# A change to a kernel

A Trainium2 kernel in Tile for eight cores. Each change is traced through the code before it is run; then its result is given, and at the end why.

## The inputs

From the reference program:

~~~python
kernel_name = 'mk_seq_preln_d1_jaxref_r8_8a84ef'
~~~

The reference program's inputs, by name, type and shape, before any split over the cores:

~~~text
L0_attn_x: bfloat16 [8, 512, 128]
L0_attn_W_qkv: bfloat16 [384, 128]
L0_attn_b_qkv: bfloat16 [384]
L0_attn_W_proj: bfloat16 [128, 128]
L0_attn_b_proj: bfloat16 [128]
L0_ffn_Wg: bfloat16 [128, 8]
L0_ffn_alpha: bfloat16 [8]
L0_ffn_ln_w: bfloat16 [8, 128]
L0_ffn_ln_b: bfloat16 [8, 128]
L0_ffn_fc1_w: bfloat16 [8, 128, 512]
L0_ffn_fc1_b: bfloat16 [8, 512]
L0_ffn_fc2_w: bfloat16 [8, 512, 128]
L0_ffn_fc2_b: bfloat16 [8, 128]
~~~

## The kernel

This version passes the check below.

~~~python
from concourse import mybir, bass
F32 = mybir.dt.float32
BF = mybir.dt.bfloat16
ALU = mybir.AluOpType
ACTF = mybir.ActivationFunctionType
ENG = mybir.EngineType
EPS = 1e-5
RLO, RHI = 1e-36, 1e25
Q = 32
def input_shard_spec():
    return {"L0_attn_x": (("core_a", "core_b", "hbm"), None, None)}
def kernel(tc, ins, outs):
    nc = tc.nc
    out = outs[0]
    x_d = ins["L0_attn_x"]
    with (
        tc.sbuf_pool(name="const", bufs=1) as cp,
        tc.sbuf_pool(name="work", bufs=2) as wp,
        tc.sbuf_pool(name="pp", bufs=8) as ppool,
        tc.psum_pool(name="ps", bufs=2) as ps,
        tc.manual_schedule(engines={ENG.PE, ENG.Activation, ENG.DVE, ENG.Pool, ENG.SP}),
    ):
        x_sb = cp.tile([128, 4, 128], BF, name="x_sb")
        xv = x_d[0, :, :].rearrange("(i p) c -> p i c", p=128)
        wq_nat = cp.tile([128, 3, 128], BF, name="wq_nat")
        bqk = cp.tile([128, 3], BF, name="bqk")
        wp_nat = cp.tile([128, 128], BF, name="wp_nat")
        bv_b = cp.tile([128, 128], BF, name="bv_b")
        bp_b = cp.tile([128, 128], BF, name="bp_b")
        al_b = cp.tile([128, 8], BF, name="al_b")
        lnw = cp.tile([128, 8], BF, name="lnw")
        lnb = cp.tile([128, 8], BF, name="lnb")
        wg_sb = cp.tile([128, 8], BF, name="wg_sb")
        fc1n = cp.tile([128, 8, 512], BF, name="fc1n")
        fcb = [cp.tile([128, 512], BF, name=f"fcb{z}") for z in range(3)]
        fc2w = cp.tile([128, 8, 4, 128], BF, name="fc2w")
        fc2b = cp.tile([128, 128], BF, name="fc2b")
        cbp = [cp.tile([128, 128], BF, name=f"cbp{z}") for z in range(4)]
        dum = cp.tile([128, 512], BF, name="dum")
        nc.vector.memset(dum[:], 0.0)
        def load_fcb(e):
            nc.sync.dma_start(out=fcb[e % 3][127:128, :], in_=ins["L0_ffn_fc1_b"][e : e + 1, :])
        for z in range(3):
            nc.vector.memset(fcb[z][:], 0.0)
        with nc.allow_non_contiguous_dma(reason="small vectors"):
            nc.sync.dma_start(out=x_sb[:, 0:2, :], in_=xv[:, 0:2, :])
            nc.scalar.dma_start(
                out=wq_nat[:],
                in_=ins["L0_attn_W_qkv"][:, :].rearrange("(a p) c -> p a c", p=128),
            )
            nc.sync.dma_start(out=x_sb[:, 2:4, :], in_=xv[:, 2:4, :])
            nc.scalar.dma_start(
                out=bqk[:], in_=ins["L0_attn_b_qkv"][:].rearrange("(a p) -> p a", p=128)
            )
            nc.sync.dma_start(
                out=bv_b[:],
                in_=ins["L0_attn_b_qkv"][256:384].unsqueeze(0).broadcast_to([128, 128]),
            )
            nc.sync.dma_start(out=lnw[:], in_=ins["L0_ffn_ln_w"][:, :].rearrange("e c -> c e"))
            nc.sync.dma_start(out=lnb[:], in_=ins["L0_ffn_ln_b"][:, :].rearrange("e c -> c e"))
            nc.sync.dma_start(out=wp_nat[:], in_=ins["L0_attn_W_proj"][:, :])
            nc.sync.dma_start(
                out=bp_b[:], in_=ins["L0_attn_b_proj"][:].unsqueeze(0).broadcast_to([128, 128])
            )
            nc.sync.dma_start(out=wg_sb[:], in_=ins["L0_ffn_Wg"][:, :])
            for z in range(3):
                load_fcb(z)
            for h in range(2):
                nc.sync.dma_start(
                    out=fc1n[:, 4 * h : 4 * h + 4, :],
                    in_=ins["L0_ffn_fc1_w"][4 * h : 4 * h + 4, :, :].rearrange("e c f -> c e f"),
                )
            nc.sync.dma_start(
                out=al_b[:], in_=ins["L0_ffn_alpha"][:].unsqueeze(0).broadcast_to([128, 8])
            )
            for h in range(4):
                nc.sync.dma_start(
                    out=fc2w[:, 2 * h : 2 * h + 2, :, :],
                    in_=ins["L0_ffn_fc2_w"][2 * h : 2 * h + 2, :, :].rearrange(
                        "e (j p) h -> p e j h", p=128
                    ),
                )
        nc.scalar.preload_act_table(ACTF.Exp)
        ident = cp.tile([128, 128], BF, name="ident")
        nc.gpsimd.memset(ident[:], 0.0)
        nc.gpsimd.affine_select(
            out=ident[:], in_=ident[:], compare_op=ALU.not_equal, fill=1.0, base=0,
            pattern=[[-1, 128]], channel_multiplier=1,
        )
        m8c = cp.tile([128, 8, 2], BF, name="m8c")
        nc.gpsimd.memset(m8c[:], 1.0)
        nc.gpsimd.affine_select(
            out=m8c[:], in_=m8c[:], compare_op=ALU.is_ge, fill=0.0, base=0,
            pattern=[[-8, 8], [-64, 2]], channel_multiplier=1,
        )
        nc.gpsimd.affine_select(
            out=m8c[:], in_=m8c[:], compare_op=ALU.is_ge, fill=0.0, base=7,
            pattern=[[8, 8], [64, 2]], channel_multiplier=-1,
        )
        nhalf = cp.tile([128, 4], F32, name="nhalf")
        nc.gpsimd.memset(nhalf[:], -0.5)
        m8s = cp.tile([128, 8], F32, name="m8s")
        nc.vector.reduce_sum(m8s[:], m8c[:], axis=mybir.AxisListType.X)
        m8 = cp.tile([128, 8, 128], BF, name="m8")
        nc.vector.tensor_copy(m8[:], m8s[:].unsqueeze(2).broadcast_to([128, 8, 128]))
        ffn_on = []
        def misc(shape, dt, nm):
            if ffn_on and nm in ("cT_ps", "fb_ps"):
                return ps.tile(shape, dt, name=nm, tag="o", bufs=1)
            return ps.tile(shape, dt, name=nm, tag="m", bufs=3)
        o_t = {}
        cur = [0, False]
        def new_o(i):
            o_t[i] = ps.tile([128, 512], F32, name="o_ps", tag="o", bufs=1)
            cur[0] = i
        def warm(n, cols=368):
            for _ in range(n):
                nc.tensor.matmul(
                    o_t[cur[0]][:, 144 : 144 + cols], dum[:, 0:128], dum[:, 0:cols],
                    start=not cur[1], stop=not cur[1], skip_group_check=True,
                )
        wT = cp.tile([128, 3, 128], BF, name="wT")
        pT = cp.tile([128, 128], BF, name="pT")
        xnT = cp.tile([128, 4, 128], BF, name="xnT")
        kT = cp.tile([128, 4, 128], BF, name="kT")
        qm = cp.tile([128, 4, 8, 128], BF, name="qm")
        vx = cp.tile([128, 4, 16, 9], BF, name="vx")
        xb = cp.tile([128, 4, 128], F32, name="xb")
        st1 = cp.tile([128, 4, 6], F32, name="st1")
        mv1 = cp.tile([128, 4, 2], F32, name="mv1")
        ve1 = cp.tile([128, 4], F32, name="ve1")
        rs1 = cp.tile([128, 4], F32, name="rs1")
        xn_t, xT_t, qk_t, v_t, qT_t = {}, {}, {}, {}, {}
        def w_transposes():
            wT_ps = misc([128, 3, 128], BF, "wT_ps")
            for a in range(3):
                nc.tensor.transpose(wT_ps[:, a, :], wq_nat[:, a, :], ident[:])
            nc.scalar.copy(wT[:], wT_ps[:])
        def stats_a(i, n=1):
            for k in range(i, i + n):
                nc.vector.bn_stats(st1[:, k, :], x_sb[:, k, :])
        def stats_b(i, n=1):
            stats_c(i, n)
            stats_d(i, n)
            stats_e(i, n)
        def stats_c(i, n=1):
            for k in range(i, i + n):
                nc.vector.bn_aggr(mv1[:, k, :], st1[:, k, :])
        def stats_d(i, n=1):
            nc.vector.tensor_scalar_add(ve1[:, i : i + n], mv1[:, i : i + n, 1], EPS)
        def stats_e(i, n=1):
            nc.gpsimd.tensor_tensor(
                out=rs1[:, i : i + n], in0=ve1[:, i : i + n], in1=nhalf[:, 0:n], op=ALU.pow
            )
        def f_xn(i):
            xn = wp.tile([128, 128], BF, name="xn")
            nc.vector.tensor_scalar(
                out=xn[:], in0=x_sb[:, i, :], scalar1=mv1[:, i, 0:1], scalar2=rs1[:, i : i + 1],
                op0=ALU.subtract, op1=ALU.mult,
            )
            xn_t[i] = xn
        def f_T(i):
            xT_ps = misc([128, 128], BF, "xT_ps")
            nc.tensor.transpose(xT_ps[:], xn_t[i][:], ident[:])
            xT_t[i] = xT_ps
        def f_Tc(i, eng=None):
            if eng is nc.scalar:
                nc.scalar.copy(xnT[:, i, :], xT_t[i][:])
            else:
                nc.vector.tensor_copy(xnT[:, i, :], xT_t[i][:])
        def f_qk(i):
            q_ps = misc([128, 128], F32, "q_ps")
            nc.tensor.matmul(q_ps[:], wT[:, 0, :], xnT[:, i, :])
            k_ps = misc([128, 128], F32, "k_ps")
            nc.tensor.matmul(k_ps[:], wT[:, 1, :], xnT[:, i, :])
            qk_t[i] = (q_ps, k_ps)
        def f_v(i):
            v_ps = misc([128, 128], F32, "v_ps")
            nc.tensor.matmul(v_ps[:], xnT[:, i, :], wT[:, 2, :])
            v_t[i] = v_ps
        def f_kc(i, eng=None):
            if eng is nc.scalar:
                nc.scalar.activation(kT[:, i, :], qk_t[i][1][:], ACTF.Identity, bias=bqk[:, 1:2])
            else:
                nc.vector.tensor_scalar(
                    out=kT[:, i, :], in0=qk_t[i][1][:], scalar1=bqk[:, 1:2], scalar2=None,
                    op0=ALU.add,
                )
        def f_qc(i):
            qT = wp.tile([128, 128], BF, name="qT")
            nc.vector.tensor_scalar(
                out=qT[:], in0=qk_t[i][0][:], scalar1=bqk[:, 0:1], scalar2=None, op0=ALU.add,
            )
            qT_t[i] = qT
        def f_qm(i, a):
            nc.vector.tensor_tensor(
                out=qm[:, i, 4 * a : 4 * a + 4, :],
                in0=qT_t[i][:].unsqueeze(1).broadcast_to([128, 4, 128]),
                in1=m8[:, 4 * a : 4 * a + 4, :], op=ALU.mult,
            )
        def f_vc(i):
            nc.vector.tensor_tensor(
                out=vx[:, i, :, 0:8], in0=v_t[i][:].rearrange("p (h d) -> p h d", h=16),
                in1=bv_b[:].rearrange("p (h d) -> p h d", h=16), op=ALU.add,
            )
        d0 = cp.tile([128, 128], BF, name="d0")
        me = cp.tile([128, 8, 128], BF, name="me")
        iota8 = cp.tile([128, 8], F32, name="iota8")
        wgp = cp.tile([128, 8], BF, name="wgp")
        w1 = cp.tile([128, 8, 512], BF, name="w1")
        def prep_pad():
            nc.gpsimd.memset(ones[:], 1.0)
            nc.gpsimd.memset(fc2b[:], 0.0)
            for z in range(4):
                nc.gpsimd.memset(cbp[z][:], 0.0)
        def prep_pool():
            nc.gpsimd.affine_select(
                out=d0[:], in_=ident[:], compare_op=ALU.is_gt, fill=-1.0, base=127,
                pattern=[[0, 128]], channel_multiplier=-1,
            )
            nc.gpsimd.memset(d0[:, 127:128], 0.0)
            nc.gpsimd.iota(
                iota8[:], pattern=[[1, 8]], base=0, channel_multiplier=0,
                allow_small_or_imprecise_dtypes=True,
            )
        def load_fc2b():
            nc.sync.dma_start(out=fc2b[0:8, :], in_=ins["L0_ffn_fc2_b"][:, :])
        def prep_me(e, n):
            nc.gpsimd.tensor_tensor(
                out=me[:, e : e + n, :], in0=d0[:].unsqueeze(1).broadcast_to([128, n, 128]),
                in1=lnw[:, e : e + n].unsqueeze(2).broadcast_to([128, n, 128]), op=ALU.mult,
            )
            nc.gpsimd.tensor_copy(me[:, e : e + n, 127:128], lnb[:, e : e + n].unsqueeze(2))
        def prep_xb(i):
            nc.gpsimd.tensor_tensor(out=xb[:, i, :], in0=x_sb[:, i, :], in1=bp_b[:], op=ALU.add)
        s_small, w1_t = {}, {}
        def small_pe():
            pT_ps = misc([128, 128], BF, "pT_ps")
            nc.tensor.transpose(pT_ps[:], wp_nat[:], ident[:])
            wgp_ps = misc([128, 8], F32, "wgp_ps")
            nc.tensor.matmul(wgp_ps[:], d0[:], wg_sb[:])
            s_small[0] = (pT_ps, wgp_ps)
        def small_dve():
            pT_ps, wgp_ps = s_small[0]
            nc.vector.tensor_copy(pT[:], pT_ps[:])
            nc.vector.tensor_copy(wgp[:], wgp_ps[:])
        def prep_pe(e):
            w1_ps = misc([128, 512], F32, "w1_ps")
            nc.tensor.matmul(w1_ps[:], me[:, e, :], fc1n[:, e, :])
            w1_t[e] = w1_ps
        def prep_dve(e):
            nc.vector.tensor_tensor(
                out=w1[:, e, :], in0=w1_t[e][:], in1=fcb[e % 3][:], op=ALU.add,
            )
            if e + 3 < 8:
                load_fcb(e + 3)
        hT = cp.tile([128, 4, 128], BF, name="hT")
        acc = cp.tile([128, 4, 128], F32, name="acc")
        comb = cp.tile([128, 4, 8], F32, name="comb")
        PAIRS = []
        for i in range(4):
            PAIRS.append((i, i))
            PAIRS += [(i, j) for j in range(i)]
        NP = len(PAIRS)
        s_t, p_t = {}, {}
        pv_n = [0] * 4
        def qk(k):
            p, a = divmod(k, 2)
            i, j = PAIRS[p]
            s_ps = ps.tile([128, 2, 4, 128], F32, name="s_ps", tag="s", bufs=2)
            for g in range(2):
                nc.tensor.matmul(
                    s_ps[:, g, :, :], kT[64 * g : 64 * g + 64, j, :],
                    qm[64 * g : 64 * g + 64, i, 4 * a : 4 * a + 4, :],
                    tile_position=(64 * g, 0),
                )
            s_t[p, a] = s_ps
        def ex(k):
            p, a = divmod(k, 2)
            i, j = PAIRS[p]
            p_sb = ppool.tile([128, 8, 128], BF, name="p_sb")
            nc.scalar.activation(
                p_sb[:], s_t.pop((p, a))[:].rearrange("p a b t -> p (a b) t"), ACTF.Exp,
                scale=8 ** -0.5,
            )
            if i == j:
                nc.gpsimd.affine_select(
                    out=p_sb[:], in_=p_sb[:], compare_op=ALU.is_ge, fill=0.0, base=0,
                    pattern=[[0, 8], [1, 128]], channel_multiplier=-1,
                )
            p_t[p, a] = p_sb
        def pv(k):
            p, a = divmod(k, 2)
            i, j = PAIRS[p]
            done = pv_n[i]
            pv_n[i] += 1
            if done == 0 and i > 0:
                new_o(i)
            cur[1] = True
            p_sb = p_t.pop((p, a))
            for n in range(8):
                h = (n // 4) * 8 + a * 4 + n % 4
                nc.tensor.matmul(
                    o_t[i][:, 9 * h : 9 * h + 9], p_sb[:, n, :], vx[:, j, h, :],
                    start=(done == 0 and n == 0), stop=(done == 2 * i + 1 and n == 7),
                    skip_group_check=True,
                )
        on_t, oT_t, oTs_t, pr_t, x1_t, mv_t, ab_t, rr_t, h_t, hT_t = ({} for _ in range(10))
        lg_t, c_t, cb_t, cTp_t, cT_t, fb_t, th_t = ({} for _ in range(7))
        chk = cp.tile([128, 4, 17], F32, name="chk")
        ones = cp.tile([128, Q], BF, name="ones")
        rd_t, st_t, dl_t, ix_t = {}, {}, {}, {}
        def o_view(i):
            return o_t[i][:, 0:144].rearrange("p (h d) -> p h d", h=16)
        def rden(i):
            rd_t[i] = chk[:, i, 0:16]
            nc.vector.reciprocal(rd_t[i], o_view(i)[:, :, 8])
        def on_dve(i):
            on_t[i] = wp.tile([128, 16, 8], BF, name="on")
            nc.vector.tensor_tensor(
                out=on_t[i][:], in0=o_view(i)[:, :, 0:8],
                in1=rd_t[i].unsqueeze(2).broadcast_to([128, 16, 8]), op=ALU.mult,
            )
        def oT_pe(i):
            oT_t[i] = misc([128, 128], BF, "oT_ps")
            nc.tensor.transpose(oT_t[i][:], on_t[i][:].rearrange("p h d -> p (h d)"), ident[:])
        def oT_dve(i):
            oTs_t[i] = wp.tile([128, 128], BF, name="oT")
            nc.vector.tensor_copy(oTs_t[i][:], oT_t[i][:])
        def pr_pe(i):
            pr_t[i] = misc([128, 128], F32, "pr_ps")
            nc.tensor.matmul(pr_t[i][:], oTs_t[i][:], pT[:])
        def x1a(i):
            x1_t[i] = wp.tile([128, 128], F32, name="x1", bufs=4)
            nc.vector.tensor_tensor(out=x1_t[i][:], in0=pr_t[i][:], in1=xb[:, i, :], op=ALU.add)
        def x1b(i):
            st_t[i] = wp.tile([128, 6], F32, name="st")
            nc.vector.bn_stats(st_t[i][:], x1_t[i][:])
        def x1c(i):
            mv_t[i] = wp.tile([128, 2], F32, name="mv", bufs=4)
            nc.vector.bn_aggr(mv_t[i][:], st_t[i][:])
        def rr_pool(i):
            ab = wp.tile([128, 2], F32, name="ab", bufs=4)
            nc.gpsimd.tensor_scalar(
                out=ab[:, 0:1], in0=mv_t[i][:, 1:2], scalar1=1.0 + EPS, scalar2=EPS * EPS,
                op0=ALU.mult, op1=ALU.add,
            )
            nc.gpsimd.tensor_scalar_add(ab[:, 1:2], mv_t[i][:, 1:2], EPS)
            ab_t[i] = ab
            rr_t[i] = wp.tile([128, 2], F32, name="rr", bufs=4)
            nc.gpsimd.tensor_tensor(out=rr_t[i][:], in0=ab[:], in1=nhalf[:, 0:2], op=ALU.pow)
        def h_dve(i):
            h_sb = wp.tile([128, 128], BF, name="h_sb")
            nc.vector.tensor_scalar(
                out=h_sb[:], in0=x1_t[i][:], scalar1=mv_t[i][:, 0:1], scalar2=rr_t[i][:, 0:1],
                op0=ALU.subtract, op1=ALU.mult,
            )
            nc.vector.memset(h_sb[:, 127:128], 1.0)
            h_t[i] = h_sb
        def hT_pe(i):
            hT_t[i] = misc([128, 128], BF, "hT_ps")
            nc.tensor.transpose(hT_t[i][:], h_t[i][:], ident[:])
        def hT_dve(i):
            nc.vector.tensor_copy(hT[:, i, :], hT_t[i][:])
        def lg_pe(i):
            lg_t[i] = misc([128, 8], F32, "lg_ps")
            nc.tensor.matmul(lg_t[i][:], hT[:, i, :], wgp[:])
        rat_t = {}
        def rat_pool(i):
            rr = rr_t[i]
            rat_t[i] = wp.tile([128, 1], F32, name="rat", bufs=4)
            nc.gpsimd.tensor_scalar(
                out=rat_t[i][:], in0=rr[:, 1:2], scalar1=rr[:, 0:1], scalar2=ab_t[i][:, 0:1],
                op0=ALU.mult, op1=ALU.mult,
            )
        def chk_pool(i):
            nc.gpsimd.tensor_copy(chk[:, i, 16:17], mv_t[i][:, 1:2])
        chk_b = cp.tile([128, 68], BF, name="chk_b")
        flag = cp.tile([Q, 1], F32, name="flag")
        flags = cp.tile([Q, 8, 1], F32, name="flags")
        bad_i = cp.tile([Q, 1], mybir.dt.int32, name="bad_i")
        chk_t = {}
        def chk_all_pool():
            cl = cp.tile([128, 68], F32, name="cl")
            cv = chk[:].rearrange("p i c -> p (i c)")
            nc.gpsimd.tensor_scalar(
                out=cl[:], in0=cv, scalar1=RLO, scalar2=RHI, op0=ALU.max, op1=ALU.min
            )
            chk_t[1] = (cl, cv)
        def chk_eq_dve():
            cl, cv = chk_t[1]
            nc.vector.tensor_tensor(out=chk_b[:], in0=cl[:], in1=cv, op=ALU.is_equal)
        def chk_pe():
            chk_t[0] = misc([Q, 68], F32, "fb_ps")
            nc.tensor.matmul(chk_t[0][:], ones[:], chk_b[:])
        def chk_dve():
            cnt = cp.tile([Q, 1], F32, name="cnt")
            nc.vector.reduce_sum(cnt[:], chk_t[0][:], axis=mybir.AxisListType.X)
            nc.vector.tensor_scalar(
                out=flag[:], in0=cnt[:], scalar1=128 * 68 - 0.5, scalar2=None, op0=ALU.is_lt
            )
        def bad_dve():
            nc.vector.reduce_max(bad_i[:], flags[:, :, 0], axis=mybir.AxisListType.X)
        def gate_dve(i):
            m8v = wp.tile([128, 8], F32, name="m8v")
            nc.vector.max(m8v[:], lg_t[i][:])
            ix_t[i] = wp.tile([128, 8], mybir.dt.uint32, name="ix", bufs=4)
            nc.vector.max_index(ix_t[i][:], m8v[:], lg_t[i][:])
            dl_t[i] = wp.tile([128, 1], F32, name="dl", bufs=4)
            nc.vector.scalar_tensor_tensor(
                out=dl_t[i][:], in0=m8v[:, 0:1], scalar=m8v[:, 1:2], in1=rat_t[i][:],
                op0=ALU.subtract, op1=ALU.mult,
            )
        def comb_a(i):
            th = wp.tile([128, 1], F32, name="th")
            nc.scalar.activation(th[:], dl_t[i][:], ACTF.Tanh, scale=0.5)
            th_t[i] = th
        def comb_p(i):
            th = th_t[i]
            ixf = wp.tile([128, 2], F32, name="ixf")
            nc.gpsimd.tensor_copy(ixf[:], ix_t[i][:, 0:2])
            ww = wp.tile([128, 2], F32, name="ww")
            nc.gpsimd.tensor_scalar(
                out=ww[:, 0:1], in0=th[:], scalar1=0.5, scalar2=0.5, op0=ALU.mult, op1=ALU.add
            )
            nc.gpsimd.tensor_scalar(
                out=ww[:, 1:2], in0=th[:], scalar1=-0.5, scalar2=0.5, op0=ALU.mult, op1=ALU.add
            )
            c1 = wp.tile([128, 8], F32, name="c1")
            c2 = wp.tile([128, 8], F32, name="c2")
            nc.gpsimd.tensor_scalar(
                out=c1[:], in0=iota8[:], scalar1=ixf[:, 0:1], scalar2=ww[:, 0:1],
                op0=ALU.is_equal, op1=ALU.mult,
            )
            nc.gpsimd.tensor_scalar(
                out=c2[:], in0=iota8[:], scalar1=ixf[:, 1:2], scalar2=ww[:, 1:2],
                op0=ALU.is_equal, op1=ALU.mult,
            )
            nc.gpsimd.tensor_tensor(out=c1[:], in0=c1[:], in1=c2[:], op=ALU.add)
            nc.gpsimd.tensor_tensor(out=comb[:, i, :], in0=c1[:], in1=al_b[:], op=ALU.mult)
            nc.gpsimd.tensor_copy(cbp[i][:, 0:8], comb[:, i, :])
        def cT_pe(i):
            cTp_t[i] = misc([128, 128], BF, "cT_ps")
            nc.tensor.transpose(cTp_t[i][:], cbp[i][:], ident[:])
        def cT_dve(i):
            cT_t[i] = wp.tile([128, 128], BF, name="cT")
            nc.vector.tensor_copy(cT_t[i][:], cTp_t[i][:])
        def fb_pe(i):
            fb_t[i] = misc([128, 128], F32, "fb_ps")
            nc.tensor.matmul(fb_t[i][:], cT_t[i][:], fc2b[:])
        acc2 = cp.tile([128, 4, 128], F32, name="acc2")
        def fb_dve(i):
            nc.vector.tensor_tensor(
                out=acc2[:, i, :], in0=fb_t[i][:], in1=acc2[:, i, :], op=ALU.add,
            )
        mine = cp.tile([128, 4, 128], BF, name="mine")
        every = cp.tile([Q, 4, 8, 128 // Q, 128], BF, name="every")
        hp_t, a_t, y_t = {}, {}, {}
        def fc1(n):
            i, ep = divmod(n, 4)
            h_ps = ps.tile([128, 2, 4, 128], F32, name="h_ps", tag="s", bufs=2)
            for e2 in range(2):
                for j in range(4):
                    nc.tensor.matmul(
                        h_ps[:, e2, j, :], w1[:, 2 * ep + e2, 128 * j : 128 * j + 128],
                        hT[:, i, :],
                    )
            hp_t[n] = h_ps
        def gelu(n):
            a_sb = wp.tile([128, 2, 4, 128], BF, name="a_sb", bufs=3)
            h_ps = hp_t.pop(n)
            for lo, hi in [(0, 1), (1, 2)] if n == 15 else [(0, 2)]:
                nc.scalar.activation(
                    a_sb[:, lo:hi, :, :].rearrange("p a b t -> p (a b t)"),
                    h_ps[:, lo:hi, :, :].rearrange("p a b t -> p (a b t)"),
                    ACTF.Gelu_apprx_tanh,
                )
            a_t[n] = a_sb
        def fc2(n):
            i, ep = divmod(n, 4)
            a_sb = a_t.pop(n)
            for e2 in range(2):
                if e2 == 0 or n == 15:
                    y_ps = misc([128, 2, 128], F32, "y_ps")
                for j in range(4):
                    nc.tensor.matmul(
                        y_ps[:, e2, :], a_sb[:, e2, j, :], fc2w[:, 2 * ep + e2, j, :],
                        start=(j == 0), stop=(j == 3),
                    )
                y_t[n, e2] = y_ps
        def ffn_acc(n):
            i, ep = divmod(n, 4)
            c = [comb[:, i, e : e + 1] for e in (2 * ep, 2 * ep + 1)]
            y = [y_t.pop((n, e2))[:, e2, :] for e2 in range(2)]
            a0, a1 = acc[:, i, :], acc2[:, i, :]
            nc.vector.scalar_tensor_tensor(
                out=a0, in0=y[0], scalar=c[0], in1=x1_t[i][:] if ep == 0 else a0,
                op0=ALU.mult, op1=ALU.add,
            )
            if ep == 0:
                nc.vector.tensor_scalar(
                    out=a1, in0=y[1], scalar1=c[1], scalar2=None, op0=ALU.mult,
                )
            else:
                nc.vector.scalar_tensor_tensor(
                    out=a1, in0=y[1], scalar=c[1], in1=a1, op0=ALU.mult, op1=ALU.add,
                )
            if ep == 3:
                nc.vector.tensor_tensor(out=mine[:, i, :], in0=a0, in1=a1, op=ALU.add)
        new_o(0)
        warm(8)
        w_transposes()
        stats_a(0, 2)
        stats_c(0, 2)
        stats_d(0)
        stats_d(1)
        stats_e(0)
        stats_e(1)
        nc.gpsimd.memset(vx[:, :, :, 8:9], 1.0)
        prep_pool()
        f_xn(0)
        stats_a(2)
        f_xn(1)
        stats_a(3)
        stats_c(2, 2)
        stats_d(2, 2)
        stats_e(2, 2)
        warm(4, 128)
        f_T(0)
        f_T(1)
        f_Tc(0, nc.scalar)
        f_qk(0)
        f_qc(0)
        f_Tc(1)
        f_kc(0, nc.scalar)
        f_qm(0, 0)
        f_qm(0, 1)
        prep_me(0, 4)
        f_qk(1)
        warm(2, 256)
        qk(0)
        f_qc(1)
        f_kc(1)
        qk(1)
        f_qm(1, 0)
        f_qm(1, 1)
        f_v(0)
        f_xn(2)
        warm(2)
        NB = lambda f, *a: (lambda: f(*a))
        PE = {
            0: [NB(f_T, 2), NB(f_v, 1), NB(warm, 2)],
            1: [NB(f_qk, 2), NB(warm, 1)],
            2: [NB(small_pe), NB(warm, 2)],
            3: [NB(f_v, 2)],
            4: [NB(prep_pe, 0), NB(oT_pe, 0)],
            5: [NB(f_T, 3), NB(warm, 1, 128)],
            6: [NB(f_qk, 3), NB(prep_pe, 1), NB(warm, 1, 128)],
            7: [NB(pr_pe, 0), NB(f_v, 3)],
            8: [NB(prep_pe, 2), NB(oT_pe, 1)],
            9: [NB(prep_pe, 3)],
            10: [NB(pr_pe, 1), NB(warm, 1, 256)],
            11: [NB(prep_pe, 4)],
            12: [NB(hT_pe, 0), NB(prep_pe, 5), NB(warm, 1, 256)],
            13: [NB(lg_pe, 0)],
            14: [NB(prep_pe, 6), NB(oT_pe, 2)],
            15: [NB(pr_pe, 2), NB(warm, 1, 256)],
            16: [NB(hT_pe, 1), NB(warm, 1, 256)],
            17: [NB(lg_pe, 1), NB(prep_pe, 7)],
            18: [NB(hT_pe, 2), NB(warm, 1)],
            19: [NB(lg_pe, 2)],
        }
        DV = {
            0: [NB(f_Tc, 2), NB(f_vc, 0)],
            1: [NB(f_qc, 2), NB(f_kc, 2), NB(f_qm, 2, 0), NB(f_vc, 1)],
            2: [NB(f_qm, 2, 1), NB(small_dve)],
            3: [NB(rden, 0), NB(on_dve, 0), NB(f_vc, 2), NB(prep_xb, 0), NB(prep_xb, 1)],
            4: [NB(prep_dve, 0), NB(oT_dve, 0)],
            5: [NB(f_Tc, 3)],
            6: [NB(f_qc, 3), NB(f_kc, 3), NB(prep_dve, 1), NB(prep_pad), NB(load_fc2b)],
            7: [NB(rden, 1), NB(on_dve, 1), NB(f_vc, 3), NB(f_qm, 3, 0)],
            8: [NB(x1a, 0), NB(oT_dve, 1), NB(x1b, 0), NB(f_qm, 3, 1), NB(x1c, 0),
                NB(rr_pool, 0), NB(rat_pool, 0), NB(chk_pool, 0), NB(prep_dve, 2), NB(prep_xb, 2), NB(prep_xb, 3)],
            9: [NB(prep_dve, 3)],
            10: [NB(h_dve, 0), NB(x1a, 1)],
            11: [NB(x1b, 1), NB(prep_dve, 4), NB(x1c, 1)],
            12: [NB(hT_dve, 0), NB(prep_dve, 5)],
            13: [NB(rden, 2), NB(on_dve, 2), NB(gate_dve, 0), NB(rr_pool, 1), NB(rat_pool, 1), NB(chk_pool, 1)],
            14: [NB(prep_dve, 6), NB(oT_dve, 2)],
            15: [NB(h_dve, 1), NB(x1a, 2)],
            16: [NB(x1b, 2), NB(hT_dve, 1), NB(x1c, 2), NB(rr_pool, 2), NB(rat_pool, 2), NB(chk_pool, 2)],
            17: [NB(gate_dve, 1), NB(prep_dve, 7), NB(h_dve, 2), NB(comb_p, 0)],
            18: [NB(hT_dve, 2)],
            19: [NB(gate_dve, 2)],
        }
        AC = {17: [NB(comb_a, 0)]}
        PV_AT = {5: 4, 6: 3, 9: 8, 10: 7, 15: 14, 16: 13}
        for k in range(20):
            for f in AC.get(k, []):
                f()
            ex(k)
            if k + 2 < 20:
                qk(k + 2)
            else:
                fc1(k - 18)
            if k >= 2 and k not in (4, 8, 14):
                pv(PV_AT.get(k, k - 2))
            if k == 4:
                f_xn(3)
                prep_me(4, 4)
            for f in PE[k]:
                f()
            if k in (4, 8, 14):
                pv(k - 2)
            for f in DV[k]:
                f()
        pv(18)
        pv(19)
        rden(3)
        on_dve(3)
        ffn_on.append(1)
        FPE = {
            0: [NB(oT_pe, 3), NB(cT_pe, 0)],
            1: [NB(pr_pe, 3), NB(fb_pe, 0)],
            3: [NB(cT_pe, 1)],
            4: [NB(fb_pe, 1)],
            5: [NB(hT_pe, 3)],
            6: [NB(cT_pe, 2), NB(lg_pe, 3)],
            8: [NB(fb_pe, 2)],
            10: [NB(chk_pe)],
            12: [NB(cT_pe, 3)],
            13: [NB(fb_pe, 3)],
        }
        FDV = {
            0: [NB(oT_dve, 3), NB(cT_dve, 0)],
            1: [NB(x1a, 3), NB(fb_dve, 0), NB(x1b, 3)],
            2: [NB(x1c, 3), NB(rr_pool, 3), NB(rat_pool, 3)],
            3: [NB(cT_dve, 1), NB(h_dve, 3), NB(chk_pool, 3), NB(chk_all_pool)],
            5: [NB(hT_dve, 3), NB(fb_dve, 1)],
            6: [NB(cT_dve, 2), NB(gate_dve, 3)],
            9: [NB(fb_dve, 2), NB(chk_eq_dve)],
            10: [NB(chk_dve)],
            12: [NB(cT_dve, 3)],
            13: [NB(bad_dve), NB(fb_dve, 3)],
        }
        FAC = {
            1: [NB(comb_a, 1), NB(comb_p, 1)],
            3: [NB(comb_a, 2), NB(comb_p, 2)],
            10: [NB(comb_a, 3), NB(comb_p, 3)],
        }
        GUARD = (ENG.PE, ENG.Activation, ENG.DVE, ENG.Pool, ENG.SP)
        def send(cc, i):
            g = every[:, i, :, :, :]
            inc = cc.remote_dma_broadcast_einops(
                g, mine[:, i, :], remote_sem=cc.sems[i],
                repeat="R (p q) f -> S p R q f", sizes={"p": Q},
            )
            cc.wait_inc(cc.sems[i], inc, acquire=[g])
            nc.sync.dma_start(out=ov[i], in_=g.rearrange("p r q c -> p r (q c)"))
        ov = out[:, :, :].rearrange("b (i p q) c -> i p b (q c)", p=Q, q=128 // Q)
        with tc.collective(
            replica_groups=[list(range(8))], shared_outs=[every[:], flags[:]], sems=5
        ) as cc:
            for n in range(16):
                for f in FAC.get(n, []):
                    f()
                gelu(n)
                if n + 2 < 16:
                    fc1(n + 2)
                fc2(n)
                for f in FPE.get(n, []):
                    f()
                ffn_acc(n)
                for f in FDV.get(n, []):
                    f()
                if n == 10:
                    inc = cc.remote_dma_broadcast_einops(
                        flags[:], flag[:], remote_sem=cc.sems[4], repeat="R p f -> S p R f",
                    )
                    cc.wait_inc(cc.sems[4], inc, acquire=[flags[:]])
                if n == 15:
                    bad = nc.values_load(
                        bad_i[0:1, 0:1], engines=GUARD, min_val=0, max_val=1,
                        skip_runtime_bounds_check_because="a maximum of comparison results",
                    )
                if n % 4 == 3:
                    send(cc, n // 4)
        def shifted_tile(i):
            new_o(i)
            for h in range(16):
                g, j = divmod(h, 8)
                s_ps = ps.tile([128, 2, 4, 128], F32, name="s_ps", tag="s", bufs=2)
                nc.tensor.matmul(
                    s_ps[:, 0, 0 : i + 1, :], qm[64 * g : 64 * g + 64, i, j, :],
                    kT[64 * g : 64 * g + 64, 0 : i + 1, :], tile_position=(64 * g, 0),
                )
                lg = wp.tile([128, 4, 128], F32, name="l_sb")
                nc.scalar.mul(lg[:, 0 : i + 1, :], s_ps[:, 0, 0 : i + 1, :], 8 ** -0.5)
                nc.gpsimd.affine_select(
                    out=lg[:, i, :], in_=lg[:, i, :], compare_op=ALU.is_ge, fill=-3e38, base=0,
                    pattern=[[-1, 128]], channel_multiplier=1,
                )
                lf = lg[:, 0 : i + 1, :].rearrange("p i s -> p (i s)")
                nm = wp.tile([128, 1], F32, name="nm")
                nc.vector.reduce_max(nm[:], lf, axis=mybir.AxisListType.X)
                nc.vector.tensor_scalar(
                    out=nm[:], in0=nm[:], scalar1=-1.0, scalar2=None, op0=ALU.mult
                )
                pr = wp.tile([128, 4, 128], BF, name="pf")
                nc.scalar.activation(
                    pr[:, 0 : i + 1, :].rearrange("p i s -> p (i s)"), lf, ACTF.Exp, bias=nm[:]
                )
                for k in range(i + 1):
                    t_ps = misc([128, 128], BF, "t_ps")
                    nc.tensor.transpose(t_ps[:], pr[:, k, :], ident[:])
                    t_sb = wp.tile([128, 128], BF, name="t_sb")
                    nc.vector.tensor_copy(t_sb[:], t_ps[:])
                    nc.tensor.matmul(
                        o_t[i][:, 9 * h : 9 * h + 9], t_sb[:], vx[:, k, h, :],
                        start=(h == 0 and k == 0), stop=(h == 15 and k == i),
                        skip_group_check=True,
                    )
            for f in (rden, on_dve, oT_pe, oT_dve, pr_pe, x1a, x1b, x1c, rr_pool, rat_pool,
                      h_dve, hT_pe, hT_dve, lg_pe, gate_dve, comb_a, comb_p):
                f(i)
        with tc.If(bad, preferred_fallthrough_block=False):
            for i in range(4):
                shifted_tile(i)
            with tc.collective(
                replica_groups=[list(range(8))], shared_outs=[every[:]], sems=4
            ) as cc:
                for n in range(16):
                    fc1(n)
                    gelu(n)
                    fc2(n)
                    ffn_acc(n)
                    if n % 4 == 0:
                        for f in (cT_pe, cT_dve, fb_pe, fb_dve):
                            f(n // 4)
                    if n % 4 == 3:
                        send(cc, n // 4)
~~~

## The check

Each version is built for the chip and then run in the instruction-level simulator with its race detector on. The run must end, and the outputs must be finite and agree with the reference within bounds. A version can fail by a data race, a semaphore race, a deadlock, NaN or inf, wrong values, a read of memory that it has not written, or a refusal by the build. The simulator fills memory that was never written with NaN and refuses most reads of bytes that still belong to an earlier tile. Tile gives a tile its slot at its first write; tiles of one tag take their slots in the order in which the code first writes them, while other ready work may be reordered; a deadlock over slots is found when the kernel is built.

## Change 1, to the kernel above

~~~diff
--- before.py
+++ after.py
@@ -105,8 +105,10 @@
         nc.vector.tensor_copy(m8[:], m8s[:].unsqueeze(2).broadcast_to([128, 8, 128]))
         ffn_on = []
         def misc(shape, dt, nm):
-            if ffn_on and nm in ("cT_ps", "fb_ps"):
+            if ffn_on and nm != "y_ps":
                 return ps.tile(shape, dt, name=nm, tag="o", bufs=1)
+            return ps.tile(shape, dt, name=nm, tag="m", bufs=3)
+        def misc2(shape, dt, nm):
             return ps.tile(shape, dt, name=nm, tag="m", bufs=3)
         o_t = {}
         cur = [0, False]
@@ -450,30 +452,42 @@
             nc.tensor.matmul(fb_t[i][:], cT_t[i][:], fc2b[:])
         acc2 = cp.tile([128, 4, 128], F32, name="acc2")
         def fb_dve(i):
-            nc.vector.tensor_tensor(
-                out=acc2[:, i, :], in0=fb_t[i][:], in1=acc2[:, i, :], op=ALU.add,
-            )
+            if i < 2:
+                nc.vector.tensor_copy(acc2[:, i, :], fb_t[i][:])
+            else:
+                nc.vector.tensor_tensor(
+                    out=acc2[:, i, :], in0=fb_t[i][:], in1=acc2[:, i, :], op=ALU.add,
+                )
         mine = cp.tile([128, 4, 128], BF, name="mine")
         every = cp.tile([Q, 4, 8, 128 // Q, 128], BF, name="every")
         hp_t, a_t, y_t = {}, {}, {}
         def fc1(n):
             i, ep = divmod(n, 4)
-            h_ps = ps.tile([128, 2, 4, 128], F32, name="h_ps", tag="s", bufs=2)
+            if n == 2:
+                h = [misc2([128, 4, 128], F32, "h2_ps") for _ in range(2)]
+            else:
+                h_ps = ps.tile([128, 2, 4, 128], F32, name="h_ps", tag="s", bufs=2)
+                h = [h_ps[:, 0, :, :], h_ps[:, 1, :, :]]
             for e2 in range(2):
                 for j in range(4):
                     nc.tensor.matmul(
-                        h_ps[:, e2, j, :], w1[:, 2 * ep + e2, 128 * j : 128 * j + 128],
+                        h[e2][:, j, :], w1[:, 2 * ep + e2, 128 * j : 128 * j + 128],
                         hT[:, i, :],
                     )
-            hp_t[n] = h_ps
+            hp_t[n] = h if n == 2 else h_ps
         def gelu(n):
             a_sb = wp.tile([128, 2, 4, 128], BF, name="a_sb", bufs=3)
             h_ps = hp_t.pop(n)
-            for lo, hi in [(0, 1), (1, 2)] if n == 15 else [(0, 2)]:
+            if n == 2:
+                parts = [(0, 1, h_ps[0][:]), (1, 2, h_ps[1][:])]
+            elif n == 15:
+                parts = [(z, z + 1, h_ps[:, z, :, :]) for z in range(2)]
+            else:
+                parts = [(0, 2, h_ps[:].rearrange("p a b t -> p (a b) t"))]
+            for lo, hi, src in parts:
                 nc.scalar.activation(
                     a_sb[:, lo:hi, :, :].rearrange("p a b t -> p (a b t)"),
-                    h_ps[:, lo:hi, :, :].rearrange("p a b t -> p (a b t)"),
-                    ACTF.Gelu_apprx_tanh,
+                    src.rearrange("p b t -> p (b t)"), ACTF.Gelu_apprx_tanh,
                 )
             a_t[n] = a_sb
         def fc2(n):
@@ -497,7 +511,7 @@
                 out=a0, in0=y[0], scalar=c[0], in1=x1_t[i][:] if ep == 0 else a0,
                 op0=ALU.mult, op1=ALU.add,
             )
-            if ep == 0:
+            if ep == 0 and i >= 2:
                 nc.vector.tensor_scalar(
                     out=a1, in0=y[1], scalar1=c[1], scalar2=None, op0=ALU.mult,
                 )
@@ -567,8 +581,8 @@
             15: [NB(pr_pe, 2), NB(warm, 1, 256)],
             16: [NB(hT_pe, 1), NB(warm, 1, 256)],
             17: [NB(lg_pe, 1), NB(prep_pe, 7)],
-            18: [NB(hT_pe, 2), NB(warm, 1)],
-            19: [NB(lg_pe, 2)],
+            18: [],
+            19: [NB(cT_pe, 0)],
         }
         DV = {
             0: [NB(f_Tc, 2), NB(f_vc, 0)],
@@ -588,10 +602,11 @@
             13: [NB(rden, 2), NB(on_dve, 2), NB(gate_dve, 0), NB(rr_pool, 1), NB(rat_pool, 1), NB(chk_pool, 1)],
             14: [NB(prep_dve, 6), NB(oT_dve, 2)],
             15: [NB(h_dve, 1), NB(x1a, 2)],
-            16: [NB(x1b, 2), NB(hT_dve, 1), NB(x1c, 2), NB(rr_pool, 2), NB(rat_pool, 2), NB(chk_pool, 2)],
-            17: [NB(gate_dve, 1), NB(prep_dve, 7), NB(h_dve, 2), NB(comb_p, 0)],
-            18: [NB(hT_dve, 2)],
-            19: [NB(gate_dve, 2)],
+            16: [NB(x1b, 2), NB(hT_dve, 1), NB(x1c, 2)],
+            17: [NB(gate_dve, 1), NB(prep_dve, 7), NB(comb_p, 0), NB(rr_pool, 2), NB(rat_pool, 2),
+                 NB(chk_pool, 2)],
+            18: [],
+            19: [NB(cT_dve, 0)],
         }
         AC = {17: [NB(comb_a, 0)]}
         PV_AT = {5: 4, 6: 3, 9: 8, 10: 7, 15: 14, 16: 13}
@@ -615,38 +630,50 @@
             for f in DV[k]:
                 f()
         pv(18)
+        fb_pe(0)
+        fb_dve(0)
+        h_dve(2)
         pv(19)
+        hT_pe(2)
+        hT_dve(2)
         rden(3)
         on_dve(3)
+        fc1(2)
         ffn_on.append(1)
         FPE = {
-            0: [NB(oT_pe, 3), NB(cT_pe, 0)],
-            1: [NB(pr_pe, 3), NB(fb_pe, 0)],
-            3: [NB(cT_pe, 1)],
-            4: [NB(fb_pe, 1)],
-            5: [NB(hT_pe, 3)],
-            6: [NB(cT_pe, 2), NB(lg_pe, 3)],
-            8: [NB(fb_pe, 2)],
+            0: [NB(oT_pe, 3)],
+            1: [NB(pr_pe, 3)],
+            2: [NB(cT_pe, 1)],
+            3: [NB(fb_pe, 1)],
+            4: [NB(lg_pe, 2)],
+            6: [NB(hT_pe, 3)],
+            7: [NB(lg_pe, 3)],
+            8: [NB(cT_pe, 2)],
+            9: [NB(fb_pe, 2)],
             10: [NB(chk_pe)],
-            12: [NB(cT_pe, 3)],
-            13: [NB(fb_pe, 3)],
+            11: [NB(cT_pe, 3)],
+            12: [NB(fb_pe, 3)],
         }
         FDV = {
-            0: [NB(oT_dve, 3), NB(cT_dve, 0)],
-            1: [NB(x1a, 3), NB(fb_dve, 0), NB(x1b, 3)],
-            2: [NB(x1c, 3), NB(rr_pool, 3), NB(rat_pool, 3)],
-            3: [NB(cT_dve, 1), NB(h_dve, 3), NB(chk_pool, 3), NB(chk_all_pool)],
-            5: [NB(hT_dve, 3), NB(fb_dve, 1)],
-            6: [NB(cT_dve, 2), NB(gate_dve, 3)],
-            9: [NB(fb_dve, 2), NB(chk_eq_dve)],
+            0: [NB(oT_dve, 3)],
+            1: [NB(x1a, 3), NB(x1b, 3)],
+            2: [NB(x1c, 3), NB(rr_pool, 3), NB(rat_pool, 3), NB(cT_dve, 1)],
+            3: [NB(fb_dve, 1)],
+            4: [NB(gate_dve, 2), NB(chk_pool, 3), NB(chk_all_pool)],
+            5: [NB(h_dve, 3), NB(chk_eq_dve)],
+            6: [NB(hT_dve, 3)],
+            7: [NB(gate_dve, 3)],
+            8: [NB(cT_dve, 2)],
+            9: [NB(fb_dve, 2)],
             10: [NB(chk_dve)],
-            12: [NB(cT_dve, 3)],
-            13: [NB(bad_dve), NB(fb_dve, 3)],
+            11: [NB(cT_dve, 3)],
+            12: [NB(fb_dve, 3)],
+            13: [NB(bad_dve)],
         }
         FAC = {
             1: [NB(comb_a, 1), NB(comb_p, 1)],
-            3: [NB(comb_a, 2), NB(comb_p, 2)],
-            10: [NB(comb_a, 3), NB(comb_p, 3)],
+            7: [NB(comb_a, 2), NB(comb_p, 2)],
+            11: [NB(comb_a, 3), NB(comb_p, 3)],
         }
         GUARD = (ENG.PE, ENG.Activation, ENG.DVE, ENG.Pool, ENG.SP)
         def send(cc, i):
@@ -665,7 +692,7 @@
                 for f in FAC.get(n, []):
                     f()
                 gelu(n)
-                if n + 2 < 16:
+                if 0 < n < 14:
                     fc1(n + 2)
                 fc2(n)
                 for f in FPE.get(n, []):
@@ -733,8 +760,11 @@
                     fc1(n)
                     gelu(n)
                     fc2(n)
+                    if n < 2:
+                        for f in (cT_pe, cT_dve, fb_pe, fb_dve):
+                            f(n)
                     ffn_acc(n)
-                    if n % 4 == 0:
+                    if n in (8, 12):
                         for f in (cT_pe, cT_dve, fb_pe, fb_dve):
                             f(n // 4)
                     if n % 4 == 3:
~~~

### Trace

**Step 1. Diff, hunk by hunk.**
- `misc`: once `ffn_on` is set, every name except `"y_ps"` gets tag `"o"`, bufs=1 (before: only `cT_ps` and `fb_ps`). `misc2` always gives tag `"m"`, bufs=3.
- `fb_dve`: rows 0 and 1 of `acc2` are copied from PSUM, rows 2 and 3 still added.
- `fc1`/`gelu`: trip 2 uses two one-bank `"m"` tiles instead of a two-bank `"s"` tile.
- `ffn_acc`: `acc2` is initialised by multiply only for `i >= 2`.
- `PE`/`DV` 16 to 19: `hT`, `lg` and gate of tile 2 leave; `cT(0)` enters; `rr_pool(2)` and its companions move to 17.
- Tail: `fb_pe(0)`, `fb_dve(0)`, `h_dve(2)`, `hT_pe(2)`, `hT_dve(2)`, `fc1(2)` come before `ffn_on.append(1)`.
- `FPE`/`FDV`/`FAC`: retimed.
- Main loop: `fc1(n + 2)` for n = 1..13.
- Fallback: bias product for rows 0 and 1 at n = 0, 1 before `ffn_acc`; rows 2 and 3 at 8, 12.

**Step 2. PSUM space.** `"o"` is one bank, `"m"` three, `"s"` two tiles of 2*4*128*4 = 4096 B, so four banks. The sum is 8 banks, which the Trainium skill's PSUM page gives as the total. An `h2_ps` tile is 512 fp32, exactly one bank. The space is unchanged.

**Step 3. Does `fc1(2)` starve tag `"m"`?** First-write order near there: `cT_ps(0)`, `fb_ps(0)`, `hT_ps(2)`, `h2` twice, `y(0)`, `y(1)`. The earlier three are read by `cT_dve(0)`, `fb_dve(0)` and `hT_dve(2)`, all written before `fc1(2)`. At worst `y(1)` waits for `gelu(2)`. That needs only the already issued `fc1(2)` and the third of three `a_sb` slots, and no result of `fc2(1)`. No cycle.

**Step 4. Main `fc1` trips.** `fc1(0)` and `fc1(1)` come at k = 18, 19; `fc1(2)` in the tail; n = 1 gives 3, n = 6 gives 8, n = 13 gives 15. All sixteen occur once. `fc1(8)` reads `hT[:, 2, :]`, written in the tail; `fc1(12)` at n = 10 reads `hT[:, 3, :]`, written at n = 6.

**Step 5. `acc2` before its first read.** Row 0: `fb_dve(0)` in the tail precedes `ffn_acc(0)`, which now reads `a1`. Row 1: `fb_dve(1)` at n = 3, `ffn_acc(4)` after. Row 2: `ffn_acc(8)` writes, `fb_dve(2)` at 9 adds. Row 3: `ffn_acc(12)` writes and `FDV[12]` follows it in the same trip. Each sum is complete before its `ep == 3`.

**Step 6. Gate chains.** `rr_pool(2)` at k = 17 follows `x1c(2)` at 16 and precedes `h_dve(2)`. `gate_dve(2)` at n = 4 precedes `comb_a(2)` at 7, and `ffn_acc(8)` follows. `gate_dve(3)` at 7 precedes `comb_a(3)` at 11, with `cT_pe(3)` in the same trip after it. `chk_all_pool` at 4 has all four rows: the last denominators come from `rden(3)`, and `chk_pool(3)` stands just before it. `chk_pe` at 10 follows `chk_eq_dve` at 5, and the flag broadcast follows `chk_dve`.

**Step 7. Tag `"o"` in the main loop.** After `on_dve(3)` the sequence is `oT(3)` 0, `pr(3)` 1, `cT(1)` 2, `fb(1)` 3, `lg(2)` 4, `hT(3)` 6, `lg(3)` 7, `cT(2)` 8, `fb(2)` 9, `chk` 10, `cT(3)` 11, `fb(3)` 12. Each is read by VectorE in its own trip, before the next first write. The single slot suffices here.

**Step 8. `gelu` shapes.** The ordinary case flattens `[128, 8, 128]` to 1024 columns, matching `a_sb`. Trip 2 and trip 15 flatten `[128, 4, 128]` to 512 against one half of `a_sb`. ScalarE may read PSUM and write SBUF, so the operands are legal.

**Step 9. Who else calls `misc` after `ffn_on`?** `shifted_tile` is unchanged by the diff, yet it calls `misc([128, 128], BF, "t_ps")`. It is traced after `ffn_on.append(1)`, and `"t_ps" != "y_ps"`, so its tag moves from `"m"` to `"o"`, bufs=1. The same function begins with `new_o(i)`, whose tile also has tag `"o"`, bufs=1. Do the two live together?

Run i = 0. `new_o(0)` takes no slot until the first write.
- h = 0, k = 0: the transpose writes `t_ps`, taking the only `"o"` slot; `tensor_copy` reads it, and the slot can be freed. The matmul into `o_t[i][:, 9 * h : 9 * h + 9]` is the first write of `o_ps`, which takes the slot.
- h = 1, k = 0: the transpose writes a fresh `t_ps` and needs the `"o"` slot again. `o_ps` holds it. Its remaining accessors are the matmuls for h = 1..15 and the reads in `rden(0)` and `on_dve(0)`, which come after all heads.

The h = 1 matmul reads `t_sb`, copied from that second `t_ps`. So `t_ps` waits for the release of `o_ps`, the release waits for `on_dve(0)`, and that waits for the h = 1 matmul, which needs `t_ps`. The cycle closes.

**Step 10. Can anything break the cycle?** `misc2` would give `"m"`, but it is called only in `fc1`. `ffn_on` is never emptied. Reordering cannot help, since tiles of one tag take their slots in the order in which the code first writes them, so `o_ps` comes before the second `t_ps`, and the rest of the chain is one of data. Is the block perhaps unreached? `tc.If(bad, ...)` is a run-time branch, and its Python body, `for i in range(4): shifted_tile(i)`, is traced in every build. The slots must therefore be assigned whatever the value of `bad`.

**Step 11. Rest of the fallback.** `oT_pe`, `pr_pe`, `hT_pe` and `lg_pe` come after `on_dve(i)` and are drained one by one, so tag `"o"` would serve them. n = 0 and 1 write `acc2` rows 0 and 1 before `ffn_acc(0)` and `ffn_acc(4)`; 8 and 12 add afterwards. These are sound.

**Step 12. Weighing.** The main path shows no fault. The fallback asks for two live tiles in a one-slot tag, on every schedule and at the second head of the first tile. The forecast is a deadlock over slots, found while the kernel is built, before any simulated value exists.

Verdict before the run: it deadlocks (chance of passing: 3 in 100).

### Result

The version deadlocked.

~~~text
concourse.bass_interp.DeadlockException: Deadlock detected!
Tile t_ps_1295 (needed by I-1296, InstMatmult from kernel.py::742) is waiting for a slot of tag 'o' of pool 'ps' (bufs=1); all of that tag's slots are held by o_ps_1265.
If the tiles on a line above must be live at the same time, raise bufs= for their tag or give some of them another tag.
Core 0, ins I-1298, InstTensorCopy from kernel.py::744 deadlocked waiting for instruction I-1296, InstMatmult from kernel.py::742 to complete in instruction I-1298
Core 0, ins I-1299, InstMatmult from kernel.py::745 deadlocked waiting for instruction I-1298, InstTensorCopy from kernel.py::744 to complete in instruction I-1299
Core 0, ins I-1299, InstMatmult from kernel.py::745 deadlocked waiting for instruction I-1296, InstMatmult from kernel.py::742 to start in instruction I-1299
Core 0, ins I-1301, InstMatmult from kernel.py::720 deadlocked waiting for instruction I-1299, InstMatmult from kernel.py::745 to start in instruction I-1301
Core 0, ins I-1303, InstActivation from kernel.py::725 deadlocked waiting for instruction I-1301, InstMatmult from kernel.py::720 to complete in instruction I-1303
Core 0, ins I-1304, InstTensorScalarAffineSelect from kernel.py::726 deadlocked waiting for instruction I-1303, InstActivation from kernel.py::725 to complete in instruction I-1304
Core 0, ins I-1308, InstTensorReduce from kernel.py::732 deadlocked waiting for instruction I-1304, InstTensorScalarAffineSelect from kernel.py::726 to complete in instruction I-1308
Core 0, ins I-1308, InstTensorReduce from kernel.py::732 deadlocked waiting for instruction I-1303, InstActivation from kernel.py::725 to complete in instruction I-1308
Core 0, ins I-1308, InstTensorReduce from kernel.py::732 deadlocked waiting for instruction I-1298, InstTensorCopy from kernel.py::744 to start in instruction I-1308
Core 0, ins I-1309, InstTensorScalarPtr from kernels/tile_own_9bc0
~~~

## Trying a fix

Step 9 found this fault: `t_ps_1295`, needed by the transpose I-1296, waits for the only slot of tag `'o'`, held by `o_ps_1265`. The repair here keeps `t_ps` off that tag; `misc2` does so, leaving the change's other tiles there. Other fallback calls follow `on_dve(i)`.

~~~diff
--- before.py
+++ after.py
@@ -739,5 +739,5 @@
                 )
                 for k in range(i + 1):
-                    t_ps = misc([128, 128], BF, "t_ps")
+                    t_ps = misc2([128, 128], BF, "t_ps")
                     nc.tensor.transpose(t_ps[:], pr[:, k, :], ident[:])
                     t_sb = wp.tile([128, 128], BF, name="t_sb")
~~~

Tag `"m"` has three slots, and each `t_ps` is released by its own `tensor_copy`, without waiting for `o_ps`. The eight-bank total stays. The risk is a second fault that the build stop hid: the one-slot sequence in the main loop, or the reordered `acc2` sums. Both recount as sound: every `"o"` tile is drained before the next one, and each row is written before it is read. A pass is likely. Chance of passing: 93 in 100.

The patched version passed the check.

The pass confirms that the slots can be assigned with `t_ps` on tag `"m"`, and that the reordered main loop meets the check; the patched version was not run on a chip. It does not show whether the body of `tc.If` was executed. The patch cures the fault, adds no order, and gives up only the change's move of `t_ps`. Exempting `"t_ps"` in the test of `misc` would serve as well.

## Why change 1 failed

Two tiles that must be live at once need two slots; the message itself says so. Before the change, `misc` sent only `cT_ps` and `fb_ps` to tag `"o"` once `ffn_on` was set. A `t_ps` therefore used one of the three `"m"` slots while `o_ps` was still accumulating.

On a chip. The build stops while the instructions are being ordered, so no program exists and nothing reaches a chip.

The trace in hindsight. Step 9 decided it, by following a call that the diff leaves alone to its new tag. Step 10 rightly ruled out an escape: `ffn_on` is not emptied, and the body of `tc.If` is traced in every build. The message confirms the second point, since it names instructions from inside `shifted_tile`. It does not print the head, so the place h = 1 rests on the trace. The failure could not settle the doubts closed in steps 3 to 8 on the main path, but the patched version keeps those lines and passes.

To carry over. When a change widens which tiles a helper sends to a one-slot tag by a flag set during tracing, list every later caller of the helper, unchanged ones and those under `tc.If` included. Check that the last use of the tile that holds the slot, its reads included, never depends on a tile that waits for that slot.
